# Softmax run maxima rebuilt as two segmented max scans with a masked carry fix-up, and the score reload in aggregate issued from one queue

A Trainium2 kernel in raw Bass, reviewed for correctness before it was run.

## The reference

~~~python
import numpy as np
import jax
import jax.numpy as jnp
def _softmax(x, axis=-1):
    return jax.nn.softmax(x, axis=axis)
def _gelu(x):
    return jax.nn.gelu(x, approximate=True)
def _silu(x):
    return jax.nn.silu(x)
def _sigmoid(x):
    return jax.nn.sigmoid(x)
def _layernorm(x, axis=-1, eps=1e-05):
    m = jnp.mean(x, axis=axis, keepdims=True)
    v = jnp.var(x, axis=axis, keepdims=True)
    return (x - m) / jnp.sqrt(v + eps)
def _scatter_add(tgt, idx, src, axis=0):
    return tgt.at[idx].add(src)
def _segment_sum(src, seg, n):
    return jax.ops.segment_sum(src, seg, n)
kernel_name = 'mk_gnn_resnorm_d1_gnn_r8_62e729'
def setup_inputs(seed: int=0):
    np.random.seed(seed)
    _w = jnp.asarray
    def _rec_inputs():
        import jax
        import jax.numpy as jnp
        _gk = jax.random.key(seed)
        x = 7.22e-05 + 1 * jax.random.normal(jax.random.fold_in(_gk, 1), (6250, 256), jnp.float32)
        src = jax.random.randint(jax.random.fold_in(_gk, 2), (200000,), 0, 6250, jnp.int32)
        dst = jnp.minimum((6250 * jax.random.uniform(jax.random.fold_in(_gk, 3), (200000,)) ** 2.0).astype(jnp.int32), 49999)
        _o = jnp.argsort(dst, stable=True)
        src = src[_o]
        dst = dst[_o]
        edge_attr_5 = jax.random.uniform(jax.random.fold_in(_gk, 11), (200000, 5), jnp.float32, 0.0, 99.9996)
        node_type_19 = jax.random.randint(jax.random.fold_in(_gk, 13), (6250,), 0, 19, jnp.int32)
        return (x, src, dst, edge_attr_5, node_type_19)
    x, src, dst, edge_attr_5, node_type_19 = _rec_inputs()
    def _L0_gnn_setup():
        import jax, jax.numpy as jnp
        import numpy as np
        N = 4096
        E = 16384
        IN = 256
        OUT = 256
        TD = 32
        H = 4
        T = 19
        PROJ = OUT - 2 * TD
        DK = (OUT - TD) // H
        SQRT_DK = float(np.sqrt(DK))
        LN_EPS = 1e-05
        def time_emb(t, w, b):
            return jnp.cos(jnp.log(t + 1.0)[:, None] * w[None, :] + b[None, :])
        def typed_linear(x, W, b, node_type):
            out = jnp.zeros((x.shape[0], W.shape[2]), x.dtype)
            for t in range(W.shape[0]):
                out = jnp.where((node_type == t)[:, None], x @ W[t] + b[t], out)
            return out
        def seg_softmax(att, idx, n):
            m = jax.ops.segment_max(att, idx, num_segments=n)
            e = jnp.exp(att - m[idx])
            s = jax.ops.segment_sum(e, idx, num_segments=n)
            return e / (s[idx] + 1e-16)
        key = jax.random.key(seed)
        ks = jax.random.split(key, 8)
        x = jax.random.normal(ks[0], (N, IN), jnp.float32)
        node_type = jax.random.randint(ks[1], (N,), 0, T, jnp.int32)
        edge_index = jax.random.randint(ks[2], (2, E), 0, N, jnp.int32)
        times = jax.random.uniform(ks[3], (E, 3), jnp.float32, 0.0, 100.0)
        edge_attr = jnp.concatenate([times, node_type[edge_index[0]][:, None].astype(jnp.float32), node_type[edge_index[1]][:, None].astype(jnp.float32)], axis=1)
        s = 0.02
        Wk = jax.random.normal(ks[4], (T, IN, PROJ), jnp.float32) * s
        Wq = jax.random.normal(ks[5], (T, IN, PROJ), jnp.float32) * s
        Wv = jax.random.normal(ks[6], (T, IN, PROJ), jnp.float32) * s
        bk = jnp.zeros((T, PROJ), jnp.float32)
        bq = jnp.zeros((T, PROJ), jnp.float32)
        bv = jnp.zeros((T, PROJ), jnp.float32)
        Wa = jax.random.normal(ks[7], (T, 2 * OUT, IN), jnp.float32) * s
        ba = jnp.zeros((T, IN), jnp.float32)
        gamma = jnp.ones((T, IN), jnp.float32)
        beta = jnp.zeros((T, IN), jnp.float32)
        w_time = jnp.asarray(1.0 / 10 ** np.linspace(0, 1.5, TD), jnp.float32)
        b_time = jnp.zeros((TD,), jnp.float32)
        return dict(x=x, node_type=node_type, edge_index=edge_index, edge_attr=edge_attr, Wk=Wk, bk=bk, Wq=Wq, bq=bq, Wv=Wv, bv=bv, Wa=Wa, ba=ba, gamma=gamma, beta=beta, w_time=w_time, b_time=b_time)
    _L0_gnn_all = _L0_gnn_setup()
    _L0_gnn_in = {k: v for k, v in _L0_gnn_all.items() if k in ('Wk', 'bk', 'Wq', 'bq', 'Wv', 'bv', 'Wa', 'ba', 'gamma', 'beta', 'w_time', 'b_time')}
    del _L0_gnn_all
    return {'x': x, 'src': src, 'dst': dst, 'edge_attr_5': edge_attr_5, 'node_type_19': node_type_19, 'L0_gnn_Wk': _L0_gnn_in['Wk'], 'L0_gnn_bk': _L0_gnn_in['bk'], 'L0_gnn_Wq': _L0_gnn_in['Wq'], 'L0_gnn_bq': _L0_gnn_in['bq'], 'L0_gnn_Wv': _L0_gnn_in['Wv'], 'L0_gnn_bv': _L0_gnn_in['bv'], 'L0_gnn_Wa': _L0_gnn_in['Wa'], 'L0_gnn_ba': _L0_gnn_in['ba'], 'L0_gnn_gamma': _L0_gnn_in['gamma'], 'L0_gnn_beta': _L0_gnn_in['beta'], 'L0_gnn_w_time': _L0_gnn_in['w_time'], 'L0_gnn_b_time': _L0_gnn_in['b_time']}
def reference(x, src, dst, edge_attr_5, node_type_19, L0_gnn_Wk, L0_gnn_bk, L0_gnn_Wq, L0_gnn_bq, L0_gnn_Wv, L0_gnn_bv, L0_gnn_Wa, L0_gnn_ba, L0_gnn_gamma, L0_gnn_beta, L0_gnn_w_time, L0_gnn_b_time):
    import jax
    import jax.numpy as jnp
    def _L0_gnn_ref(x, node_type, edge_index, edge_attr, Wk, bk, Wq, bq, Wv, bv, Wa, ba, gamma, beta, w_time, b_time):
        import jax, jax.numpy as jnp
        import numpy as np
        N = 4096
        E = 16384
        IN = 256
        OUT = 256
        TD = 32
        H = 4
        T = 19
        PROJ = OUT - 2 * TD
        DK = (OUT - TD) // H
        SQRT_DK = float(np.sqrt(DK))
        LN_EPS = 1e-05
        def time_emb(t, w, b):
            return jnp.cos(jnp.log(t + 1.0)[:, None] * w[None, :] + b[None, :])
        def typed_linear(x, W, b, node_type):
            out = jnp.zeros((x.shape[0], W.shape[2]), x.dtype)
            for t in range(W.shape[0]):
                out = jnp.where((node_type == t)[:, None], x @ W[t] + b[t], out)
            return out
        def seg_softmax(att, idx, n):
            m = jax.ops.segment_max(att, idx, num_segments=n)
            e = jnp.exp(att - m[idx])
            s = jax.ops.segment_sum(e, idx, num_segments=n)
            return e / (s[idx] + 1e-16)
        row, col = (edge_index[0], edge_index[1])
        n = x.shape[0]
        K = typed_linear(x, Wk, bk, node_type)
        Q = typed_linear(x, Wq, bq, node_type)
        V = typed_linear(x, Wv, bv, node_type)
        e0 = time_emb(edge_attr[:, 0], w_time, b_time)
        e1 = time_emb(edge_attr[:, 1], w_time, b_time)
        e2 = time_emb(edge_attr[:, 2], w_time, b_time)
        def edge_msgs(Kn, Qn, Vn, ek, eq):
            k = jnp.concatenate([Kn, ek], axis=1).reshape(-1, H, DK)
            q = jnp.concatenate([Qn, eq], axis=1).reshape(-1, H, DK)
            att = jnp.einsum('ehd,ed->eh', k, q.sum(axis=1)) / SQRT_DK
            v = jnp.concatenate([Vn, ek], axis=1).reshape(-1, H, DK)
            return (att, v)
        att, v = edge_msgs(K[row], Q[col], V[row], e1, e2)
        att_i, v_i = edge_msgs(K[col], Q[row], V[col], e2, e1)
        att = seg_softmax(att, col, n)
        att_i = seg_softmax(att_i, row, n)
        res = (v * att[:, :, None]).reshape(-1, H * DK)
        res = jnp.concatenate([res, e0], axis=1)
        res_i = (v_i * att_i[:, :, None]).reshape(-1, H * DK)
        res_i = jnp.concatenate([res_i, e0], axis=1)
        agg = jax.ops.segment_sum(res, col, num_segments=n) + jax.ops.segment_sum(res_i, row, num_segments=n)
        h = jnp.concatenate([agg, agg], axis=1)
        o = typed_linear(h, Wa, ba, node_type)
        y = o + x
        mu = y.mean(axis=-1, keepdims=True)
        var = y.var(axis=-1, keepdims=True)
        yn = (y - mu) / jnp.sqrt(var + LN_EPS)
        return yn * gamma[node_type] + beta[node_type]
    edge_index = jnp.stack([src, dst])
    x = _layernorm(x + _L0_gnn_ref(x, node_type_19, edge_index, edge_attr_5, L0_gnn_Wk, L0_gnn_bk, L0_gnn_Wq, L0_gnn_bq, L0_gnn_Wv, L0_gnn_bv, L0_gnn_Wa, L0_gnn_ba, L0_gnn_gamma, L0_gnn_beta, L0_gnn_w_time, L0_gnn_b_time), axis=-1)
    return x
_drawn_inputs = setup_inputs
def setup_inputs(seed=0):
    import zlib
    import numpy as np
    out = dict(_drawn_inputs(seed))
    spreads = {'L0_gnn_bk': (0.0, 0.8),
     'L0_gnn_bq': (0.0, 0.8),
     'L0_gnn_bv': (0.0, 0.8),
     'L0_gnn_ba': (0.0, 0.8),
     'L0_gnn_gamma': (1.0, 0.2),
     'L0_gnn_beta': (0.0, 0.1),
     'L0_gnn_b_time': (0.0, 0.1)}
    factors = {'L0_gnn_Wk': 8.0, 'L0_gnn_Wq': 8.0, 'L0_gnn_Wv': 8.0}
    for name, (base, spread) in spreads.items():
        noise = np.random.default_rng([zlib.crc32(name.encode()), seed]).standard_normal(out[name].shape)
        drawn = base * np.exp(spread * noise) if base else spread * noise
        out[name] = jnp.asarray(drawn.astype(out[name].dtype))
    for name, factor in factors.items():
        out[name] = (out[name] * factor).astype(out[name].dtype)
    return out
~~~

## The kernel before

This version passed the check below.

Parts that the change does not touch are left out, as marked.

~~~python
import math
from contextlib import ExitStack
import numpy as np
import concourse.bass as bass
from concourse import mybir
F32 = mybir.dt.float32
BF16 = mybir.dt.bfloat16
F16 = mybir.dt.float16
I32 = mybir.dt.int32
ALU = mybir.AluOpType
ACT = mybir.ActivationFunctionType
AX = mybir.AxisListType.X
P = 128
MAGIC = 12582912.0
LOW = -1.0e38
PAD_LO = 128.0
LN_EPS = 1e-05
class Sizes:
    def __init__(self, x, dst, Wk, Wa, w_time):
        self.N, self.IN = x.shape
        self.E = dst.shape[0]
        self.T, _, self.PROJ = Wk.shape
# ... lines 23 to 75 left out
class Scope:
# ... lines 77 to 79 left out
    def sb(self, name, shape, dt=F32):
        return self.ctx.enter_context(self.nc.sbuf_tensor(f"{self.tag}_{name}", shape, dt))
    def pb(self, name, shape=(P, 512), dt=F32):
        return self.ctx.enter_context(self.nc.psum_tensor(f"{self.tag}_{name}", list(shape), dt))
    def far(self, name, shape, dt=F32):
        return self.ctx.enter_context(self.nc.sbuf_tensor(f"{self.tag}_{name}", shape, dt, side="right"))
    def sem(self, name):
        self.held.append(self.nc.alloc_semaphore(f"{self.tag}_{name}"))
# ... lines 88 to 117 left out
def projection_weights(nc, k, S, w, Wk, bk, Wq, bq, Wv, bv):
    KO = S.QO + S.DK
# ... lines 120 to 127 left out
def group_nodes(nc, k, S, ntype, slots, w, *params):
    T, NO, CN, NTT, N = S.T, S.NO, S.CN, S.NTT, S.N
    RN = N - CN * P
    per = 512 // NO
    parts = [(t, min(t + per, T)) for t in range(0, T, per)]
    with ExitStack() as ctx:
# ... lines 134 to 154 left out
        NIN = 16 * ((CN > 0) + (RN > 0))
# ... lines 156 to 248 left out
def project(nc, k, S, x, w, table, joint):
    H, DK, PROJ, T, KC, B, NBT, N, IN = S.H, S.DK, S.PROJ, S.T, S.KC, S.B, S.NBT, S.N, S.IN
    TAIL = PROJ - (H - 1) * DK
    WN, QO = S.TW, S.QO
    RB = 4
    RK = 3
    with ExitStack() as ctx:
# ... lines 256 to 274 left out
        def _(pool):
# ... lines 276 to 285 left out
            for n in range(NBT):
                if n + RB - 1 < NBT:
                    gathers(n + RB - 1)
                for j in range(B):
                    pool.wait_ge(s_kv, n * B + j + 1)
                    pool.sem_inc(s_turn, 1)
                    nc.gpsimd.indirect_dma_start(table, bass.IndirectOffsetOnAxis(k.nodes[:, n * B + j:n * B + j + 1], 0), kv[n % RK][:, j, :], None,
                                                 bounds_check=last_node, oob_is_err=False).then_inc(s_sc[n % RK], 16)
        @block.tensor
        def _(pe):
# ... lines 296 to 330 left out
        def _(dve):
# ... lines 332 to 346 left out
            for n in range(NBT):
                types = tile_types(nc, k, S, nc.vector, n)
                if n >= RK:
                    dve.wait_ge(s_sc[n % RK], 16 * B * (n // RK))
                for j in range(B):
                    dve.wait_ge(s_p, n * B + j + 1)
                    nc.vector.tensor_tensor(kv[n % RK][:, j, :], pP[j][:, 0:WN], flat[:, bass.ds(types[j] * WN, WN)], ALU.add).then_inc(s_kv, 1)
def sort_edges(nc, k, S, src, dst, edge_attr, recs, otile1, bys, far, e, table, w_time, b_time):
    CT, SG, NO = S.CT, S.SG, S.NO
# ... lines 356 to 369 left out
def count_owners(nc, k, S, src, dst, edge_attr, recs, own, piece, inval, ln, ramp_hi, oh_lo, oh_hi, base):
    CT, CE, REST, SG, NO, NT = S.CT, S.CE, S.REST, S.SG, S.NO, S.NT
    NG = CT // SG
    LN = S.LN
    TC = -(-NT // 4)
    assert TC <= 512
    with ExitStack() as ctx:
# ... lines 377 to 397 left out
        def _(sp):
            sp.wait_ge(s_c, 1)
            for d, a in enumerate((dst, src)):
                sp.dma_start(raw[:, d, 0:CE], a[0:CE * P].rearrange("(p c) -> p c", p=P)).then_inc(s_in, 16)
                if REST:
                    sp.dma_start(raw[0:REST, d, CE:CE + 1], a[CE * P:].unsqueeze(1)).then_inc(s_in, 16)
            sp.wait_ge(s_c, 2)
            sp.dma_start(ea[:, 0:CE, :], edge_attr[0:CE * P, :].rearrange("(p c) f -> p c f", p=P)).then_inc(s_ea, 16)
            if REST:
# ... lines 407 to 414 left out
        def _(act):
            act.wait_ge(s_ea, 32 if REST else 16)
            nc.scalar.activation(ln[:], ea[:, :, 0:3], ACT.Ln, bias=1.0)
        @block.gpsimd
# ... lines 419 to 423 left out
        def _(dve):
            link, _ = chain(dve, s_dve)
            nc.vector.memset(raw[:, :, CE:CT], 100 * P).then_inc(s_c, 1)
            nc.vector.memset(ea[:, CE:CT, :], 0.0).then_inc(s_c, 1)
            nc.vector.memset(zero[:], 0.0).then_inc(s_c, 1)
            link(nc.vector.memset(padrec[:], 0.0))
            nc.vector.memset(padrec[:, :, S.ONE:S.ONE + 1], 1.0)
# ... lines 431 to 434 left out
            link(nc.vector.tensor_copy(ramp_hi[:], bc(st[:, 0, :], 2, SG)))
            dve.wait_ge(s_in, 64 if REST else 32)
            link(nc.vector.tensor_copy(own[:], raw[:]))
            link(nc.vector.tensor_scalar(raw[:], raw[:], P - 1, None, ALU.bitwise_and))
# ... lines 439 to 451 left out
            link(nc.vector.tensor_copy(hs[:].rearrange("p l o -> p (l o)"), pH[:, 0:LN * NO]))
            nc.vector.tensor_reduce(tot[:], hs[:].rearrange("p l o -> p o l"), op=ALU.add, axis=AX).then_inc(s_hc, 1)
            dve.wait_ge(s_o, 1)
            starts(nc, S, k, link, st, sti, zero, junk, stc, base[:], hs, pO)
# ... lines 456 to 462 left out
        def _(pe):
            pe.wait_ge(s_c, 3)
            nc.tensor.matmul(pH[:, 0:LN * NO], zero[:, 0:P], zero[:], start=True, stop=True).then_inc(s_h, 1)
            with pe.Fori(0, NG // 2) as i:
                for par in range(2):
# ... lines 468 to 473 left out
            nc.tensor.matmul(pO[0][:, 0:NO], k.below[:], tot[:], start=True, stop=True)
            nc.tensor.matmul(pO[1][:, 0:NO], k.ones[:], tot[:], start=True, stop=True).then_inc(s_o, 1)
            pe.wait_ge(s_oc, 1)
            for n in range(4):
# ... lines 478 to 480 left out
def starts(nc, S, k, link, st, sti, zero, junk, stc, base, hs, pO):
    NO, LN = S.NO, S.LN
# ... lines 483 to 494 left out
def place_edges(nc, k, S, recs, otile1, bys, e, table, w_time, b_time, own, piece, inval, ln, ramp_hi, oh_lo, oh_hi, base):
    CT, SG, NO, NT, REC, LN = S.CT, S.SG, S.NO, S.NT, S.REC, S.LN
    NG = CT // SG
    U = 4
    LO = LN * NO
    HALF = LN // 2
    TC = -(-NT // 4)
    with ExitStack() as ctx:
# ... lines 503 to 546 left out
        PARTS = 52
        BL = NT // PARTS
        assert BL * PARTS == NT
        @block.sync
        def _(sp):
# ... lines 552 to 567 left out
            for c in range(PARTS):
                sp.wait_ge(s_addr, max(1, NG * c // PARTS))
                sp.dma_start(rows_of[:, c * BL:(c + 1) * BL, :], bc(none[:], 1, BL)).then_inc(s_clear, 16)
            sp.wait_ge(s_first, 1)
# ... lines 572 to 607 left out
        def _(pe):
# ... lines 609 to 614 left out
            def agree(g, u):
                n = U * g + u
                pe.wait_ge(s_tlo, n + 1)
                for b in range(2):
                    pe.wait_ge(s_m[b], n)
                    for t in range(HALF):
                        c = b * HALF + t
                        last = nc.tensor.matmul(pA[b][:, t, :], t_lo[:, u % 2, c, :], t_lo[:, u % 2, c, :], start=True, stop=True)
                    last.then_inc(s_a[b], 1)
            def look_up(g, par, u):
                d, n = u % 2, U * g + u
# ... lines 626 to 644 left out
            for d, of in enumerate((base[:].rearrange("p l o -> p (l o)"), prod[:, 0].rearrange("p l o -> p (l o)"))):
                nc.tensor.matmul(pC[d][:, 0:LO], k.ident[:], of, start=True, stop=True).then_inc(s_cnt[d], 1)
            transposes(0, 0, 0)
            agree(0, 0)
# ... lines 649 to 664 left out
            nc.tensor.matmul(ahead[0][:, 0:NO], k.below[:], tot[:], start=True, stop=True)
            nc.tensor.matmul(ahead[1][:, 0:NO], k.ones[:], tot[:], start=True, stop=True).then_inc(s_pre, 1)
            pe.wait_ge(s_ge, 1)
            flat = ge.rearrange("o b e -> o (b e)")
# ... lines 669 to 673 left out
        def _(dve):
            nc.vector.memset(none[:], 0.0).then_inc(s_none, 1)
            dve.wait_ge(s_none, 1)
            nc.vector.memset(none[:, S.SC + S.H:S.SC + S.H + 1], -1.0).then_inc(s_none, 1)
            nc.vector.memset(zero[:], 0.0)
            nc.vector.memset(prod[:, 0], 0.0).then_inc(s_zero, 1)
# ... lines 680 to 685 left out
            PER = 4
# ... lines 687 to 694 left out
            def earlier(n, u):
                for b in range(2):
                    dve.wait_ge(s_a[b], n + 1)
                    nc.vector.tensor_tensor(same[:, u % 2, b], pA[b][:], bc(quarter[:], 1, HALF), ALU.mult).then_inc(s_m[b], 1)
            for d in range(2):
                low_digits(d, 0, 0)
# ... lines 701 to 744 left out
            link(nc.vector.tensor_copy(hs.rearrange("p l o -> p (l o)"), pC[1][:, 0:LO]))
            nc.vector.tensor_reduce(tot[:], hs.rearrange("p l o -> p o l"), op=ALU.add, axis=AX).then_inc(s_tot, 1)
            dve.wait_ge(s_pre, 1)
            ahead = [pA[b][:].rearrange("p a e -> p (a e)") for b in range(2)]
            starts(nc, S, k, link, st, sti, zero, stj, stc, first, hs, ahead)
            nc.vector.tensor_copy(first_t[:].rearrange("p o l -> p l o"), first).then_inc(s_first, 1)
            for b in range(NT // P):
                last = nc.vector.tensor_scalar(ge[:, b, :], k.ramp[0:NO, :], float(b * P), stc[0:NO, 0:1], ALU.add, ALU.is_ge)
# ... lines 753 to 774 left out
def exchange(nc, k, S, e, table, recs, spill, mid, runs, bys):
    NT, G, DK, PROJ, TD, H, NO, N, RC, REC = S.NT, S.G, S.DK, S.PROJ, S.TD, S.H, S.NO, S.N, S.RC, S.REC
    NS = NT // G
    GW = S.GW
    KE = PROJ + TD
    VK = 2 * PROJ
    QT = DK - TD
    F3 = 3 * TD
    HG = G // 2
    XT = HG * F3
    RW = TD + S.TW + TD
    RB = TD + S.KW
    RQ = TD + S.QO
    R = 3
    PER = 12
    TAIL = NS - NS // PER * PER
    NOW = S.NOW
    assert TAIL >= 4
    with ExitStack() as ctx:
# ... lines 794 to 823 left out
        recs_v = recs[0:P * NT, :].rearrange("(p c) f -> p c f", p=P)
        def rounds(eng, step):
            with eng.Fori(0, NS // PER) as i:
                for j in range(PER):
# ... lines 828 to 831 left out
        def _(sp):
# ... lines 833 to 837 left out
            def step(n, i, j, left):
# ... lines 839 to 844 left out
                sp.wait_ge(s_att, n + 1)
                sp.dma_start(runs[:, bass.ds(n * G, G), :], at[h][:]).then_inc(s_as[h], 16)
                sp.wait_ge(s_sco, n + 1)
                sp.dma_start(mid[:, bass.ds(n * G + NOW, S.LATER), :], pb[q][:, NOW:G, :]).then_inc(s_mid[q], 16)
            rounds(sp, step)
            for h in range(2):
                sp.wait_ge(s_as[h], 16 * (NS // 2))
            for q in range(R):
                sp.wait_ge(s_v[q], 16 * (-(-(NS - q) // R)))
                sp.wait_ge(s_mid[q], 16 * (-(-(NS - q) // R)))
        @block.gpsimd
        def _(pool):
# ... lines 857 to 878 left out
            for q in range(R):
                pool.wait_ge(s_fwd[q], 16 * NOW * (-(-(NS - q) // R)))
        @block.scalar
        def _(act):
            def lows(n, i, j):
                q = ring(j, 6)
                act.wait_ge(s_rec[q], 16 * (turn_of(i, j, 6, PER) + 1))
                act.wait_ge(s_oh, n - 1 if not isinstance(n, int) else max(n - 1, 0))
                nc.scalar.activation(lob[ring(j, 2)][:], rec[q][:, :, S.LO], ACT.Copy).then_inc(s_lob, 1)
            def sources(n, i, j):
# ... lines 889 to 891 left out
            def owners(n, i, j):
# ... lines 893 to 896 left out
                nc.scalar.activation(pb[r][:, :, S.SC + H:S.SC + H + 1], rec[q][:, :, S.SRC:S.SRC + 1], ACT.Copy)
                nc.scalar.activation(at[h][:, :, H:H + 1], rec[q][:, :, S.OWN:S.OWN + 1], ACT.Copy).then_inc(s_own, 1)
            def whole_turns(n):
                act.wait_ge(s_sinv, n)
# ... lines 901 to 904 left out
            def gathered(n, j):
                h, q = ring(j, 2), ring(j, R)
                act.wait_ge(s_sco, n - 1 if not isinstance(n, int) else max(n - 1, 0))
                for t in range(G):
                    act.wait_ge(s_gat, n * G + t + 1)
# ... lines 910 to 959 left out
        def _(pe):
# ... lines 961 to 970 left out
            def angles(n):
                pe.wait_ge(s_ltc, n + 1)
                for u in range(2):
                    pe.wait_ge(s_fr[u], n)
                    nc.tensor.matmul(pU[u].rearrange("p t f -> p (t f)"), logT, blk[:, u * XT:(u + 1) * XT],
                                     start=True, stop=True).then_inc(s_u[u], 1)
            def gathers(n, j):
                _, tiles = nc.values_load_multi_w_load_instructions(
# ... lines 979 to 982 left out
                for t in range(G):
# ... lines 984 to 987 left out
                    nc.tensor.matmul(pG[t % 3][:, 0:GW], ohT[ring(j, 2)][:, t, :], flat[:, bass.ds(tiles[t] * GW, GW)],
                                     start=True, stop=True).then_inc(s_gat, 1)
            def step(n, i, j, left):
                if left >= 1:
# ... lines 992 to 1001 left out
        def _(dve):
# ... lines 1003 to 1018 left out
            def step(n, i, j, left):
# ... lines 1020 to 1042 left out
                link(nc.vector.tensor_tensor(rk, rk, bc(pQ[0][:], 2, H), ALU.mult))
                nc.vector.tensor_reduce(at[h][:, :, 0:H], rk, op=ALU.add, axis=AX).then_inc(s_att, 1)
                link(nc.vector.tensor_tensor(ck, ck, bc(pQ[1][:], 2, H), ALU.mult))
                nc.vector.tensor_reduce(pb[q][:, :, S.SC:S.SC + H], ck, op=ALU.add, axis=AX).then_inc(s_sco, 1)
                assert n_link[0] == 6
            own_one_hots(0, 0)
# ... lines 1049 to 1054 left out
class Early:
# ... lines 1056 to 1061 left out
    def loads(self, act):
        S, size = self.S, self.size
        for n in range(self.count):
            if n >= size:
                act.wait_ge(self.s_sc[n % size], 16 * S.LATER * (n // size))
            m = self.first + n
            self.nc.scalar.dma_start(self.pb[n % size][:], self.mid[:, m * S.G + S.NOW:(m + 1) * S.G, :]).then_inc(self.s_pb[n % size], 16)
    def forwards(self, pool):
        S, size = self.S, self.size
        last_slot = self.nc.gpsimd.to_reg(P * S.NT - 1)
        for n in range(self.count):
            pool.wait_ge(self.s_pb[n % size], 16 * (n // size + 1))
            pool.sem_inc(self.s_turn, 1)
            for t in range(S.LATER):
                forward(self.nc, S, self.pb[n % size], t, self.bys, last_slot).then_inc(self.s_sc[n % size], 16)
        for n in range(size):
            pool.wait_ge(self.s_sc[n], 16 * S.LATER * (self.count // size))
def softmax(nc, k, S, d, att_d, keys, alpha_d, mid=None, bys=None):
    TP, SPn, H, NT2 = S.TP, S.SP, S.H, S.NT2
    C = TP * P
    SCALE = 1.0 / math.sqrt(S.DK)
    with ExitStack() as ctx:
        s = Scope(nc, ctx, f"soft{d}")
        a = s.sb("a", [SPn, H, C])
        m = s.sb("m", [SPn, H, C])
        v = s.sb("v", [SPn, H, C])
        key = s.sb("key", [SPn, C + 2])
        run = s.sb("run", [SPn, C + 1])
        low = s.sb("low", [SPn, C])
        stop = s.sb("stop", [SPn, C])
        ends = s.sb("ends", [SPn, 2 + 1, H])
        keep = s.sb("keep", [H, 2, P])
        carry = s.sb("carry", [H, P + 2])
        cin = s.sb("cin", [SPn, H])
        zero = s.sb("zero", [P, P])
        pE = s.pb("pE")
        pF = s.pb("pF")
        s_in, s_a, s_dve, s_sub, s_exp, s_c, s_t, s_e, s_f, s_k, s_x = [
            s.sem(n) for n in ("in", "a", "dve", "sub", "exp", "c", "t", "e", "f", "k", "x")]
        early = Early(nc, s, S, mid, bys, 1, 8) if bys is not None else None
        block = ctx.enter_context(nc.Block())
        w = NT2 - SPn * TP
        NIN = 1 + 2 * (SPn > 1)
        @block.sync
        def _(sp):
            kv = keys.rearrange("t e -> (t e)")
            sp.wait_ge(s_k, 1)
            sp.dma_start(key[:, 1:C + 1], kv[0:SPn * C].rearrange("(p c) -> p c", p=SPn)).then_inc(s_in, 16)
            if SPn > 1:
                with nc.allow_non_contiguous_dma(reason="one word of each partition"):
                    sp.dma_start(key[1:SPn, 0:1], kv[0:SPn * C].rearrange("(p c) -> p c", p=SPn)[0:SPn - 1, C - 1:C]).then_inc(s_in, 16)
                    sp.dma_start(key[0:SPn - 1, C + 1:C + 2], kv[0:SPn * C].rearrange("(p c) -> p c", p=SPn)[1:SPn, 0:1]).then_inc(s_in, 16)
            for h in range(H):
                sp.dma_start(a[:, h, :].rearrange("p (t e) -> p t e", e=P),
                             att_d[0:SPn * TP, h, :].rearrange("(p t) e -> p t e", p=SPn)).then_inc(s_a, 16)
            for h in range(H):
                sp.wait_ge(s_exp, h + 1)
                sp.dma_start(alpha_d[0:SPn * TP, h, :].rearrange("(p t) e -> p t e", p=SPn),
                             a[:, h, :].rearrange("p (t e) -> p t e", e=P)).then_inc(s_x, 16)
            nz = 0
            while nz * P < w * H:
                rest = alpha_d[SPn * TP:NT2, :, :].rearrange("t h e -> (t h) e")
                r = min(P, w * H - nz * P)
                sp.dma_start(rest[nz * P:nz * P + r, :], zero[0:r, :]).then_inc(s_x, 16)
                nz += 1
            sp.wait_ge(s_x, 16 * (H + nz))
        @block.tensor
        def _(pe):
            for f in range(2):
                pe.wait_ge(s_c, f + 1)
                nc.tensor.transpose(pE[0:H, f * P:f * P + SPn], ends[:, f, :], k.ident[0:SPn, 0:SPn]).then_inc(s_t, 1)
            for n in range(2):
                pe.wait_ge(s_c, 3 + n)
                nc.tensor.transpose(pE[0:H, 0:SPn], ends[:, 2, :], k.ident[0:SPn, 0:SPn]).then_inc(s_t, 1)
                pe.wait_ge(s_e, n + 1)
                src = carry[:, 0:SPn] if n % 2 == 0 else carry[:, 2:SPn + 2]
                nc.tensor.transpose(pF[0:SPn, 0:H], src, k.ident[0:H, 0:H]).then_inc(s_f, 1)
        @block.gpsimd
        def _(pool):
# ... lines 1141 to 1143 left out
        def _(act):
            if early is not None:
                early.loads(act)
            for h in range(H):
                act.wait_ge(s_sub, h + 1)
                nc.scalar.activation(a[:, h, :], a[:, h, :], ACT.Exp, scale=SCALE).then_inc(s_exp, 1)
        @block.vector
        def _(dve):
            link, _ = chain(dve, s_dve)
            link(nc.vector.memset(zero[:], 0.0))
            link(nc.vector.memset(key[:, 0:1], -2.0))
            nc.vector.memset(key[:, C + 1:C + 2], -2.0).then_inc(s_k, 1)
            dve.wait_ge(s_in, 16 * NIN)
            link(nc.vector.tensor_tensor(run[:], key[:, 1:C + 2], key[:, 0:C + 1], ALU.is_equal))
            link(nc.vector.tensor_scalar(low[:], run[:, 0:C], -LOW, LOW, ALU.mult, ALU.add))
            link(nc.vector.tensor_scalar(stop[:], run[:, 1:C + 1], -1.0, 1.0, ALU.mult, ALU.add))
            for f, src in enumerate((low[:, 0:C], run[:, 1:C + 1])):
                link(nc.vector.tensor_reduce(cin[:, f:f + 1], src, op=ALU.min, axis=AX))
                nc.vector.tensor_copy(ends[:, f, :], cin[:, f:f + 1].broadcast_to([SPn, H])).then_inc(s_c, 1)
                dve.wait_ge(s_t, f + 1)
                link(nc.vector.tensor_copy(keep[:, f, 0:SPn], pE[0:H, f * P:f * P + SPn]))
            dve.wait_ge(s_a, 16 * H)
            def scans(n, back, data0, src, dst, form, first, op0, op1):
                def at(x):
                    return x[:, ::-1] if back else x
                for h in range(H):
                    last = nc.vector.tensor_tensor_scan(at(dst[:, h, :]), at(data0), at(src[:, h, :]), first, op0, op1)
                link(last)
                link(nc.vector.memset(carry[:], first))
                edge = 0 if back else C - 1
                nc.vector.tensor_copy(ends[:, 2, :], dst[:, :, edge]).then_inc(s_c, 1)
                dve.wait_ge(s_t, 3 + n)
                nc.vector.tensor_tensor_scan(at(carry[:, 1:SPn + 1]), at(keep[:, form, 0:SPn]), at(pE[0:H, 0:SPn]), first, op0, op1).then_inc(s_e, 1)
                dve.wait_ge(s_f, n + 1)
                link(nc.vector.tensor_copy(cin[:], pF[0:SPn, 0:H]))
                for h in range(H):
                    last = nc.vector.tensor_tensor_scan(at(dst[:, h, :]), at(data0), at(src[:, h, :]), cin[:, h:h + 1], op0, op1)
                link(last)
            def last_of_run(n):
                for h in range(H):
                    last = nc.vector.tensor_tensor(m[:, h, :], m[:, h, :], stop[:], ALU.mult)
                link(last)
                scans(n, True, run[:, 1:C + 1], m, v, 1, 0.0, ALU.mult, ALU.add)
            scans(0, False, low[:], a, m, 0, LOW, ALU.add, ALU.max)
            last_of_run(1)
            for h in range(H):
                nc.vector.tensor_tensor(a[:, h, :], a[:, h, :], v[:, h, :], ALU.subtract).then_inc(s_sub, 1)
def to_runs(nc, k, S, s, d, crd, keys, att_d, load=None, mid=None, bys=None):
    NT, H, NB = S.NT, S.H, S.NB
    NK = -(-NB * 32 // P)
    att = s.sb("att", [P, NB * 32, H])
    key = s.sb("key", [P, NB * 32])
    lo_i = s.sb("lo_i", [P, NT], I32)
    keyT = s.sb("keyT", [P, NK, P])
    attT = s.sb("attT", [P, NB, P])
    pA = [s.pb(f"pA{n}", [P, 4, P]) for n in range(2)]
    pK = [s.pb(f"pK{n}", [P, 4, P]) for n in range(2)]
    s_r, s_dve, s_sp, s_key, s_t, s_c, s_kt, s_kc, s_o = [s.sem(n) for n in ("r", "dve", "sp", "key", "t", "c", "kt", "kc", "o")]
    early = Early(nc, s, S, mid, bys, 0, 4) if bys is not None else None
    block = s.ctx.enter_context(nc.Block())
# ... lines 1204 to 1208 left out
    def _(sp):
        if load is not None:
            sp.dma_start(crd[:], load).then_inc(s_r, 16)
        for n, bs in enumerate(keyed):
            sp.wait_ge(s_kc, n + 1)
# ... lines 1214 to 1216 left out
        for n, bs in enumerate(loads):
            sp.wait_ge(s_c, n + 1)
            sp.dma_start(v[:, bs[0]:bs[0] + len(bs), :], attT[:, bs[0]:bs[0] + len(bs), :]).then_inc(s_o, 16)
        sp.wait_ge(s_o, 16 * (NK + len(loads)))
    @block.vector
    def _(dve):
        if load is not None:
            dve.wait_ge(s_r, 16)
        if NB * 32 > NT:
            nc.vector.memset(key[:, NT:NB * 32], -1.0)
            nc.vector.memset(att[:, NT:NB * 32, :], 0.0)
        nc.vector.tensor_copy(key[:, 0:NT], crd[:, :, H]).then_inc(s_key, 1)
        nc.vector.tensor_copy(att[:, 0:NT, :], crd[:, :, 0:H]).then_inc(s_sp, 1)
        link, _ = chain(dve, s_dve)
        link(nc.vector.tensor_copy(lo_i[:], crd[:, :, H]))
# ... lines 1232 to 1235 left out
    def _(pe):
# ... lines 1237 to 1244 left out
        for n, bs in enumerate(loads):
            if n >= 2:
                pe.wait_ge(s_c, n - 1)
            for j, b in enumerate(bs):
                last = nc.tensor.transpose(pA[n % 2][:, j, :], att[:, b * 32:(b + 1) * 32, :].rearrange("p t h -> p (t h)"), k.ident[:])
            last.then_inc(s_t, 1)
    @block.gpsimd
    def _(pool):
# ... lines 1253 to 1255 left out
    def _(act):
# ... lines 1257 to 1263 left out
        for n, bs in enumerate(loads):
            act.wait_ge(s_t, n + 1)
            nc.scalar.activation(attT[:, bs[0]:bs[0] + len(bs), :], pA[n % 2][:, 0:len(bs), :], ACT.Copy).then_inc(s_c, 1)
def weights(nc, k, S, d, alpha_d, al, tiles=None, of=None, mid=None, bys=None):
    NB, H = S.NB, S.H
    with ExitStack() as ctx2:
# ... lines 1270 to 1283 left out
        def _(pe):
            pe.wait_ge(s_i, 16)
            for n, bs in enumerate(loads):
                if n >= 2:
                    pe.wait_ge(s_c, n - 1)
                for j, b in enumerate(bs):
                    last = nc.tensor.transpose(pA[n % 2][:, j, :], alT[:, b, :], k.ident[:])
                last.then_inc(s_t, 1)
        @block.gpsimd
        def _(pool):
# ... lines 1294 to 1296 left out
        def _(act):
            if early is not None:
                early.loads(act)
            for n, bs in enumerate(loads):
                act.wait_ge(s_t, n + 1)
                nc.scalar.activation(al[:, bs[0] * 32:(bs[-1] + 1) * 32, :].rearrange("p t h -> p (t h)"),
                                     pA[n % 2][:, 0:len(bs), :].rearrange("p b e -> p (b e)"), ACT.Copy).then_inc(s_c, 1)
def aggregate(nc, k, S, s2, d, rows_v, head, al, total, crd=None, mid=None, bys=None):
    NT, G, DK, H, VW, NO = S.NT, S.G, S.DK, S.H, S.VW, S.NO
    NS = NT // G
    AW = VW + H
    HG = G // 2
    row = [s2.sb(f"row{n}", [P, G, AW]) for n in range(4)]
    WT = G if bys is not None else G - 2
# ... lines 1311 to 1314 left out
    SETS = 1 if bys is not None else 2
# ... lines 1316 to 1320 left out
    SKIP = S.AHEAD if bys is not None else 0
    if bys is not None:
        pb = [s2.sb(f"pb{n}", [P, S.LATER, S.RC]) for n in range(4)]
        s_pb, s_sc = [[s2.sem(f"{n}{j}") for j in range(4)] for n in ("pb", "sc")]
        s_turn = s2.sem("turn")
        s_f = s2.sem("f")
        pF = [s2.pb(f"pF{n}", [P, G, H]) for n in range(4)]
    def rounds(eng, step):
        with eng.Fori(0, NS // 4 - 1) as i:
            for j in range(4):
                step(4 * i + j, j, i, 4)
        for j in range(4):
            step(NS - 4 + j, j, NS // 4 - 1, 3 - j)
    def load(eng, n, j):
        eng.dma_start(row[j][:, :, 0:VW], rows_v[:, bass.ds(n * G, G), 0:VW]).then_inc(s_v[j], 16)
    def scores(eng, parts):
        v = bys.rearrange("(c p) f -> p c f", p=P)
        for a in (NT // 8 * n for n in parts):
            eng.dma_start(crd[:, a:a + NT // 8, :], v[:, a:a + NT // 8, S.SC:S.SC + H + 1]).then_inc(s_x, 16)
    @block.gpsimd
    def _(pool):
        if bys is not None:
            last_slot = nc.gpsimd.to_reg(P * S.NT - 1)
            with pool.Fori(0, (NS - SKIP) // 4) as i:
                for j in range(4):
                    pool.wait_ge(s_pb[j], 16 * (i + 1))
                    pool.sem_inc(s_turn, 1)
                    for t in range(S.LATER):
                        forward(nc, S, pb[j], t, bys, last_slot).then_inc(s_sc[j], 16)
        else:
            def step(n, j, i, left):
                pool.wait_ge(s_v[j], 16 * (i + 1))
                r = row[j][:, WT:G, head:head + H * DK].rearrange("p t (h f) -> p t h f", h=H)
                nc.gpsimd.tensor_tensor(r, r, bc(al[:, bass.ds(n * G + WT, G - WT), :], 3, DK), ALU.mult).then_inc(s_wp, 1)
            rounds(pool, step)
    @block.sync
    def _(sp):
        for n in range(2 if bys is not None else 4):
            load(nc.sync, n, n)
        if bys is not None:
            with sp.Fori(0, (NS - SKIP) // 4) as i:
                for j in range(4):
                    sp.wait_ge(s_sc[j], 16 * S.LATER * i)
                    sp.dma_start(pb[j][:], mid[:, bass.ds((4 * i + j + SKIP) * G + S.NOW, S.LATER), :]).then_inc(s_pb[j], 16)
            for j in range(4):
                sp.wait_ge(s_sc[j], 16 * S.LATER * ((NS - SKIP) // 4))
            scores(nc.sync, range(0, 4))
            sp.wait_ge(s_x, 16 * 8)
        else:
            def step(n, j, i, left):
                if left >= 4:
                    sp.wait_ge(s_p, (n + 2) * HG)
                    load(nc.sync, n + 4, j)
            rounds(sp, step)
    @block.tensor
    def _(pe):
        def step(n, j, i, left):
            h = j % 2
            pe.wait_ge(s_oh, n + 1)
            pe.wait_ge(s_w, n + 1)
            pe.wait_ge(s_al, n + 1)
            if bys is None:
# ... lines 1383 to 1392 left out
    def _(act):
        def step(n, j, i, left):
            h = j % 2
            nc.scalar.activation(neg[h][:], k.lo[:, bass.ds(n * G, G)], ACT.Copy, scale=-1.0).then_inc(s_neg, 1)
            if bys is not None:
                nc.scalar.activation(pF[j][:], al[:, bass.ds(n * G, G), :], ACT.Copy).then_inc(s_f, 1)
            nc.scalar.activation(row[j][:, :, VW:AW], al[:, bass.ds(n * G, G), :], ACT.Copy).then_inc(s_al, 1)
            act.wait_ge(s_neg, n + 1)
            for t in range(G):
                last = nc.scalar.activation(off[:, t, :], k.ramp[:], ACT.Abs, bias=neg[h][:, t:t + 1])
            last.then_inc(s_off, 1)
            act.wait_ge(s_off, n + 1)
            act.wait_ge(s_p, n * HG)
            if bys is not None and left >= 2:
                load(nc.scalar, n + 2, (j + 2) % 4)
            nc.scalar.activation(oh[h][:], off[:], ACT.Relu, bias=1.0, scale=-1.0).then_inc(s_oh, 1)
        rounds(act, step)
        if bys is not None:
            for j in range(4):
                act.wait_ge(s_sc[j], 16 * S.LATER * ((NS - SKIP) // 4))
            scores(nc.scalar, range(4, 8))
    @block.vector
    def _(dve):
        nc.vector.memset(den[:, 0:1], 0.0).then_inc(s_p, HG)
        nc.vector.memset(den[:, 1:2], 0.0).then_inc(s_add, SETS * HG)
        def weigh(n, j, i):
            dve.wait_ge(s_v[j], 16 * (i + 1))
            r = row[j][:, 0:WT, head:head + H * DK].rearrange("p t (h f) -> p t h f", h=H)
            if bys is not None:
                dve.wait_ge(s_f, n + 1)
                factor = pF[j][:]
            else:
                factor = al[:, bass.ds(n * G, WT), :]
            nc.vector.tensor_tensor(r, r, bc(factor, 3, DK), ALU.mult).then_inc(s_w, 1)
        def add(n, j):
            _, tiles = nc.values_load_multi_w_load_instructions(
# ... lines 1429 to 1442 left out
        rounds(dve, step)
        dve.wait_ge(s_add, NS * HG + SETS * HG)
        link, _ = chain(dve, s_den)
        sums = total[:].rearrange("p (o f) -> p o f", f=AW)
# ... lines 1447 to 1457 left out
def store_sums(nc, k, S, total, joint, W, Wa, ba, b3, ones3):
    OUT, NO, N, OC = S.OUT, S.NO, S.N, S.OC
    AW = S.VW + S.H
    t = total[:].rearrange("p (o f) -> p o f", f=AW)
    with ExitStack() as ctx:
# ... lines 1463 to 1470 left out
        def _(sp):
# ... lines 1472 to 1475 left out
            sp.dma_start(joint[(NO - 1) * P:N, 0:OUT], t[0:S.LAST, NO - 1, 0:OUT]).then_inc(s_o, 16)
            sp.wait_ge(s_o, 32 if NO > 1 else 16)
        @block.scalar
        def _(act):
# ... lines 1480 to 1497 left out
def output(nc, k, S, W, joint, b3, ones3, gamma, beta, out):
    T, OUT, IN, B, NBT, N, OC = S.T, S.OUT, S.IN, S.B, S.NBT, S.N, S.OC
    RB = 4
    with ExitStack() as ctx:
# ... lines 1502 to 1524 left out
        def _(sp):
            for j, of in enumerate((gamma, beta)):
                sp.dma_start(par[:, :, j * IN:(j + 1) * IN], bc(of, 0, P)).then_inc(s_par, 16)
            for h in range(2):
                sp.wait_ge(s_sc[h], 16 * B * ((NBT + 1 - h) // 2))
        @block.gpsimd
        def _(pool):
# ... lines 1532 to 1541 left out
            for n in range(NBT):
# ... lines 1543 to 1546 left out
                for j in range(B):
                    nc.gpsimd.indirect_dma_start(out, bass.IndirectOffsetOnAxis(k.nodes[:, n * B + j:n * B + j + 1], 0), z[n % 2][:, j, :], None,
                                                 bounds_check=last_node, oob_is_err=False).then_inc(s_sc[n % 2], 16)
        @block.tensor
        def _(pe):
# ... lines 1552 to 1562 left out
            for n in range(NBT):
# ... lines 1564 to 1569 left out
                for j in range(B):
# ... lines 1571 to 1576 left out
                    nc.tensor.matmul(pP[h][j // 2][:, j % 2, :], ones3[:], b3[:, bass.ds(types[j] * IN, IN)],
                                     start=False, stop=True).then_inc(s_p, 1)
        @block.scalar
        def _(act):
# ... lines 1581 to 1605 left out
        def _(dve):
# ... lines 1607 to 1610 left out
            for m in range(NBT + 1):
# ... lines 1612 to 1639 left out
                if n >= 0:
                    if n >= 2:
                        dve.wait_ge(s_sc[n % 2], 16 * B * (n // 2))
                    for j in range(B):
                        last = nc.vector.tensor_scalar(z[n % 2][:, j, :], v[:, j, :], mean[:, 1, j:j + 1], inv[:, 1, j:j + 1], ALU.add, ALU.mult)
# ... lines 1645 to 1653 left out
def gnn_resnorm(nc, x, src, dst, edge_attr_5, node_type_19, Wk, bk, Wq, bq, Wv, bv, Wa, ba, gamma, beta, w_time, b_time, out):
    Scope.held = []
    S = Sizes(x, dst, Wk, Wa, w_time)
    slots = nc.dram_tensor("slots", [P * S.NTT, 1], I32, kind="Internal").ap()
    joint = nc.dram_tensor("joint", [S.N, S.OUT + S.IN], F32, kind="Internal").ap()
    table = nc.dram_tensor("table", [S.N, S.TW], F32, kind="Internal").ap()
    recs = nc.dram_tensor("recs", [2 * P * S.NT, S.REC], F32, kind="Internal").ap()
    spill = nc.dram_tensor("spill", [P, S.NT, S.VW], F32, kind="Internal").ap()
    mid = nc.dram_tensor("mid", [P, S.NT, S.RC], F32, kind="Internal").ap()
    bys = nc.dram_tensor("bys", [P * S.NT, S.RC], F32, kind="Internal").ap()
    runs = nc.dram_tensor("runs", [P, S.NT, S.H + 1], F32, kind="Internal").ap()
    otile1 = nc.dram_tensor("otile1", [1, S.NT], I32, kind="Internal").ap()
    keys = [nc.dram_tensor(f"keys{d}", [S.NT2, P], F32, kind="Internal").ap() for d in range(2)]
    att = [nc.dram_tensor(f"att{d}", [S.NT2, S.H, P], F32, kind="Internal").ap() for d in range(2)]
    alpha = [nc.dram_tensor(f"alpha{d}", [S.NT2, S.H, P], F32, kind="Internal").ap() for d in range(2)]
    with ExitStack() as ctx:
# ... lines 1670 to 1692 left out
        with ExitStack() as ctx2:
# ... lines 1694 to 1701 left out
            AW = S.VW + S.H
# ... lines 1703 to 1723 left out
            with ExitStack() as ctx3:
# ... lines 1725 to 1732 left out
                W = k.acc0[:, 0:S.OC * S.T * S.IN].rearrange("p (c t n) -> p c t n", c=S.OC, t=S.T)
# ... lines 1734 to 1740 left out
_INS = ["x", "src", "dst", "edge_attr_5", "node_type_19", "L0_gnn_Wk", "L0_gnn_bk", "L0_gnn_Wq", "L0_gnn_bq", "L0_gnn_Wv",
        "L0_gnn_bv", "L0_gnn_Wa", "L0_gnn_ba", "L0_gnn_gamma", "L0_gnn_beta", "L0_gnn_w_time", "L0_gnn_b_time"]
def kernel(**inputs):
# ... lines 1744 to 1747 left out
    for name in _INS:
        a = np.ascontiguousarray(inputs[name])
        arrays[f"in_{name}"] = a
        args.append(nc.dram_tensor(f"in_{name}", a.shape, mybir.dt.from_np(a.dtype), kind="ExternalInput").ap())
    out = nc.dram_tensor("out_x", inputs["x"].shape, F32, kind="ExternalOutput").ap()
# ... lines 1753 to 1756 left out
~~~

## The change

The softmax stage needs the maximum of every run of equal keys at each slot. The new version takes a forward and then a backward segmented running max. It replaces the second pass of scans with one `scalar_tensor_tensor` per head, which adds the carried value through precomputed `head` and `tail` masks. Loads of the four heads get their own semaphores, so the first scan can start before all heads have arrived. The mask scans also fill the time in which TensorE transposes the partition summaries, and `aggregate` now reloads all scores from the sync queue.

~~~diff
--- before.py
+++ after.py
@@ -1087,18 +1087,21 @@
         v = s.sb("v", [SPn, H, C])
         key = s.sb("key", [SPn, C + 2])
         run = s.sb("run", [SPn, C + 1])
         low = s.sb("low", [SPn, C])
-        stop = s.sb("stop", [SPn, C])
+        back = s.sb("back", [SPn, C])
+        head = s.sb("head", [SPn, C])
+        tail = s.sb("tail", [SPn, C])
         ends = s.sb("ends", [SPn, 2 + 1, H])
         keep = s.sb("keep", [H, 2, P])
         carry = s.sb("carry", [H, P + 2])
         cin = s.sb("cin", [SPn, H])
         zero = s.sb("zero", [P, P])
         pE = s.pb("pE")
         pF = s.pb("pF")
-        s_in, s_a, s_dve, s_sub, s_exp, s_c, s_t, s_e, s_f, s_k, s_x = [
-            s.sem(n) for n in ("in", "a", "dve", "sub", "exp", "c", "t", "e", "f", "k", "x")]
+        s_in, s_dve, s_sub, s_exp, s_c, s_t, s_e, s_f, s_k, s_x = [
+            s.sem(n) for n in ("in", "dve", "sub", "exp", "c", "t", "e", "f", "k", "x")]
+        s_a = [s.sem(f"a{h}") for h in range(H)]
         early = Early(nc, s, S, mid, bys, 1, 8) if bys is not None else None
         block = ctx.enter_context(nc.Block())
         w = NT2 - SPn * TP
         NIN = 1 + 2 * (SPn > 1)
@@ -1112,9 +1115,9 @@
                     sp.dma_start(key[1:SPn, 0:1], kv[0:SPn * C].rearrange("(p c) -> p c", p=SPn)[0:SPn - 1, C - 1:C]).then_inc(s_in, 16)
                     sp.dma_start(key[0:SPn - 1, C + 1:C + 2], kv[0:SPn * C].rearrange("(p c) -> p c", p=SPn)[1:SPn, 0:1]).then_inc(s_in, 16)
             for h in range(H):
                 sp.dma_start(a[:, h, :].rearrange("p (t e) -> p t e", e=P),
-                             att_d[0:SPn * TP, h, :].rearrange("(p t) e -> p t e", p=SPn)).then_inc(s_a, 16)
+                             att_d[0:SPn * TP, h, :].rearrange("(p t) e -> p t e", p=SPn)).then_inc(s_a[h], 16)
             for h in range(H):
                 sp.wait_ge(s_exp, h + 1)
                 sp.dma_start(alpha_d[0:SPn * TP, h, :].rearrange("(p t) e -> p t e", p=SPn),
                              a[:, h, :].rearrange("p (t e) -> p t e", e=P)).then_inc(s_x, 16)
@@ -1155,38 +1158,38 @@
             nc.vector.memset(key[:, C + 1:C + 2], -2.0).then_inc(s_k, 1)
             dve.wait_ge(s_in, 16 * NIN)
             link(nc.vector.tensor_tensor(run[:], key[:, 1:C + 2], key[:, 0:C + 1], ALU.is_equal))
             link(nc.vector.tensor_scalar(low[:], run[:, 0:C], -LOW, LOW, ALU.mult, ALU.add))
-            link(nc.vector.tensor_scalar(stop[:], run[:, 1:C + 1], -1.0, 1.0, ALU.mult, ALU.add))
-            for f, src in enumerate((low[:, 0:C], run[:, 1:C + 1])):
-                link(nc.vector.tensor_reduce(cin[:, f:f + 1], src, op=ALU.min, axis=AX))
+            link(nc.vector.tensor_scalar(back[:], run[:, 1:C + 1], -LOW, LOW, ALU.mult, ALU.add))
+            for f, src in enumerate((low, back)):
+                link(nc.vector.tensor_reduce(cin[:, f:f + 1], src[:], op=ALU.min, axis=AX))
                 nc.vector.tensor_copy(ends[:, f, :], cin[:, f:f + 1].broadcast_to([SPn, H])).then_inc(s_c, 1)
+            link(nc.vector.tensor_tensor_scan(head[:], low[:], low[:], 0.0, ALU.min, ALU.min))
+            link(nc.vector.tensor_tensor_scan(tail[:, ::-1], back[:, ::-1], back[:, ::-1], 0.0, ALU.min, ALU.min))
+            for f in range(2):
                 dve.wait_ge(s_t, f + 1)
                 link(nc.vector.tensor_copy(keep[:, f, 0:SPn], pE[0:H, f * P:f * P + SPn]))
-            dve.wait_ge(s_a, 16 * H)
-            def scans(n, back, data0, src, dst, form, first, op0, op1):
+            def highest(n, flip, same, reach, src, dst):
                 def at(x):
-                    return x[:, ::-1] if back else x
+                    return x[:, ::-1] if flip else x
                 for h in range(H):
-                    last = nc.vector.tensor_tensor_scan(at(dst[:, h, :]), at(data0), at(src[:, h, :]), first, op0, op1)
+                    if n == 0:
+                        dve.wait_ge(s_a[h], 16)
+                    last = nc.vector.tensor_tensor_scan(at(dst[:, h, :]), at(same[:]), at(src[:, h, :]), LOW, ALU.add, ALU.max)
                 link(last)
-                link(nc.vector.memset(carry[:], first))
-                edge = 0 if back else C - 1
+                link(nc.vector.memset(carry[:], LOW))
+                edge = 0 if flip else C - 1
                 nc.vector.tensor_copy(ends[:, 2, :], dst[:, :, edge]).then_inc(s_c, 1)
                 dve.wait_ge(s_t, 3 + n)
-                nc.vector.tensor_tensor_scan(at(carry[:, 1:SPn + 1]), at(keep[:, form, 0:SPn]), at(pE[0:H, 0:SPn]), first, op0, op1).then_inc(s_e, 1)
+                nc.vector.tensor_tensor_scan(at(carry[:, 1:SPn + 1]), at(keep[:, n, 0:SPn]), at(pE[0:H, 0:SPn]), LOW, ALU.add, ALU.max).then_inc(s_e, 1)
                 dve.wait_ge(s_f, n + 1)
                 link(nc.vector.tensor_copy(cin[:], pF[0:SPn, 0:H]))
                 for h in range(H):
-                    last = nc.vector.tensor_tensor_scan(at(dst[:, h, :]), at(data0), at(src[:, h, :]), cin[:, h:h + 1], op0, op1)
+                    last = nc.vector.scalar_tensor_tensor(out=dst[:, h, :], in0=reach[:], scalar=cin[:, h:h + 1], in1=dst[:, h, :],
+                                                          op0=ALU.add, op1=ALU.max)
                 link(last)
-            def last_of_run(n):
-                for h in range(H):
-                    last = nc.vector.tensor_tensor(m[:, h, :], m[:, h, :], stop[:], ALU.mult)
-                link(last)
-                scans(n, True, run[:, 1:C + 1], m, v, 1, 0.0, ALU.mult, ALU.add)
-            scans(0, False, low[:], a, m, 0, LOW, ALU.add, ALU.max)
-            last_of_run(1)
+            highest(0, False, low, head, a, m)
+            highest(1, True, back, tail, m, v)
             for h in range(H):
                 nc.vector.tensor_tensor(a[:, h, :], a[:, h, :], v[:, h, :], ALU.subtract).then_inc(s_sub, 1)
 def to_runs(nc, k, S, s, d, crd, keys, att_d, load=None, mid=None, bys=None):
     NT, H, NB = S.NT, S.H, S.NB
@@ -1332,12 +1335,8 @@
         for j in range(4):
             step(NS - 4 + j, j, NS // 4 - 1, 3 - j)
     def load(eng, n, j):
         eng.dma_start(row[j][:, :, 0:VW], rows_v[:, bass.ds(n * G, G), 0:VW]).then_inc(s_v[j], 16)
-    def scores(eng, parts):
-        v = bys.rearrange("(c p) f -> p c f", p=P)
-        for a in (NT // 8 * n for n in parts):
-            eng.dma_start(crd[:, a:a + NT // 8, :], v[:, a:a + NT // 8, S.SC:S.SC + H + 1]).then_inc(s_x, 16)
     @block.gpsimd
     def _(pool):
         if bys is not None:
             last_slot = nc.gpsimd.to_reg(P * S.NT - 1)
@@ -1361,11 +1360,13 @@
             with sp.Fori(0, (NS - SKIP) // 4) as i:
                 for j in range(4):
                     sp.wait_ge(s_sc[j], 16 * S.LATER * i)
                     sp.dma_start(pb[j][:], mid[:, bass.ds((4 * i + j + SKIP) * G + S.NOW, S.LATER), :]).then_inc(s_pb[j], 16)
+            v = bys.rearrange("(c p) f -> p c f", p=P)
             for j in range(4):
                 sp.wait_ge(s_sc[j], 16 * S.LATER * ((NS - SKIP) // 4))
-            scores(nc.sync, range(0, 4))
+            for a in range(0, NT, NT // 8):
+                sp.dma_start(crd[:, a:a + NT // 8, :], v[:, a:a + NT // 8, S.SC:S.SC + H + 1]).then_inc(s_x, 16)
             sp.wait_ge(s_x, 16 * 8)
         else:
             def step(n, j, i, left):
                 if left >= 4:
@@ -1406,12 +1407,8 @@
             if bys is not None and left >= 2:
                 load(nc.scalar, n + 2, (j + 2) % 4)
             nc.scalar.activation(oh[h][:], off[:], ACT.Relu, bias=1.0, scale=-1.0).then_inc(s_oh, 1)
         rounds(act, step)
-        if bys is not None:
-            for j in range(4):
-                act.wait_ge(s_sc[j], 16 * S.LATER * ((NS - SKIP) // 4))
-            scores(nc.scalar, range(4, 8))
     @block.vector
     def _(dve):
         nc.vector.memset(den[:, 0:1], 0.0).then_inc(s_p, HG)
         nc.vector.memset(den[:, 1:2], 0.0).then_inc(s_add, SETS * HG)
~~~

## The check

The check is the build for the chip, then a run in the instruction-level simulator with its race detector on. The run must end, and the outputs must be finite and agree with the reference within bounds. The ways it can end:

A. it passes
B. a data race: two accesses to the same memory (SBUF, PSUM or DRAM) that nothing orders, a PSUM bank conflict among them
C. a semaphore race: a wait that different increments can meet, or an increment or clear that is not ordered with a wait and can change what the wait sees
D. deadlock or hang: instructions wait on each other for ever, whether the build finds the cycle, the simulator stops, or the run times out
E. NaN or inf turns up in an output or on the way
F. wrong values: finite, but they differ from the reference by more than the check allows
G. a read of memory that was never written or still holds another tile's data, or an access out of bounds
H. the build refuses the kernel: no space, an operand or instruction that the hardware rules do not allow, or a check of the builder such as low-precision accumulation
I. the chip stops the program with an error

## The review, before the run

**Least trusted place: `pE` between the two summary transposes and the `keep` copies.**
- Before, one loop did reduce, copy to `ends[:, f, :]`, wait `s_t`, and a linked copy to `keep[:, f]`. The second `s_c` increment therefore came after VectorE had read `pE` for f=0, and TensorE's second transpose was ordered behind that read.
- Now both `ends` copies increment `s_c` to 2 before any read of `pE`. TensorE passes `pe.wait_ge(s_c, 1)` and `pe.wait_ge(s_c, 2)` and runs both transposes with nothing from VectorE between them.
- VectorE then executes `dve.wait_ge(s_t, f + 1)` with f=0, that is `s_t >= 1`, and reads `pE[0:H, 0:SPn]`.
- The f=1 transpose writes `pE[0:H, P:P + SPn]`. The columns differ, but `pE` is one 128x512 fp32 tensor, so both lie in one 2 KiB bank, and partitions 0..3 are the same quadrant.
- The Trainium skill's PSUM page says that two engines in one bank and quadrant collide even at disjoint columns, and that a guard must be by bank.
- No semaphore orders this pair. `s_t >= 1` proves only the first transpose, and TensorE waits for nothing that follows the `keep` read until `s_c >= 3`.
- The `head` and `tail` scans probably take long enough that the second transpose has finished. That is timing, not order. Waiting for `s_t >= 2` before either copy would close it.
- A checker that judges by order and by bank reports this. One that judges by bytes or by actual overlap does not.

**Other orders in softmax, found safe.**
- The n=0 transpose into `pE` needs `s_c >= 3`, which follows both linked `keep` copies.
- The n=1 transpose needs `s_c >= 4`. That increment follows `s_f >= 1`, which follows the carry scan's `s_e`, so the read of `pE` is done.
- `carry` and `ends[:, 2, :]` are rewritten only after `s_t` or `s_f` shows TensorE finished with them.
- Counts match: `s_c` reaches 4, `s_t` 4, `s_e` 2 and `s_f` 2, and every wait is covered.
- Each `s_a[h]` gets 16 and is waited at 16 before head h is scanned.
- `cin[:, 0:1]` and `cin[:, 1:2]` are disjoint, and `cin` is overwritten only after the transposes.
- The in-place `scalar_tensor_tensor` reads and writes `dst` with the same pattern, after a linked scan.

**Values.**
- `low` is exactly 0 inside a run and -1e38 at a break. `back` is the same for the next slot.
- `head` is the prefix minimum of `low` and `tail` the suffix minimum of `back`. Each is 0 only where the slot is joined to the neighbouring partition.
- The carry is `max(keep + state, edge)`, so it passes a partition only when all of it is one run.
- `carry[:, 0:SPn]` and `carry[:, 2:SPn + 2]` are the right shifts, and the outer columns hold LOW.
- `m` does not decrease within a run, so the backward max gives the run maximum, the value the old code picked out.
- The most negative sum is -2e38, which is finite in fp32. No NaN arises.

**`aggregate`.** All eight reloads of `crd` now follow the sync engine's waits for every `s_sc[j]`. The total on `s_x` is still 8 x 16 = 128, equal to the wait. ScalarE loses only its tail work. Nothing visible reads `crd` in this stage.

**Build.**
- `stop` is replaced by `back`, `head` and `tail`, a net gain of two `[SPn, C]` fp32 tensors. If C is about 1664, that is about 13 KiB per partition.
- The outer allocations are not all visible, and softmax for direction 0 also holds eight `pb` buffers, so space is a real but smaller doubt.
- There are three more semaphores per call. Reversed views and scan operands resemble forms used before. All operands start at partition 0, and the carry scan has one PSUM input.

The arithmetic and the remaining counts close. The missing order on the `pE` bank does not.

Chances: A 37%, B 47%, C 2%, D 2%, E 1%, F 3%, G 1%, H 6%, I 1%.

Forecast: B

## The result

The version failed with a data race.

~~~text
PsumBankConflict: PSUM bank conflict (core 0): DVE READ(soft0_pE) and the earlier PE WRITE(soft0_pE) both use PSUM bank 0, partitions 0-31, and nothing orders them: the earlier instruction is PE instruction #24710 and engine DVE is only synchronized with PE instructions through #24709. Two engines may not access one 2048-byte PSUM bank within the same 32-partition quadrant at the same time, reads included and whether or not their bytes overlap (here partitions 0-3 on PE and 0-3 on DVE): the bank is one single-ported RAM per partition and the hardware does not arbitrate. On trn2 the NEFF runs to completion and NRT reports TRAINIUM_NC_ERROR_TYPE_PSUM_COLLISION (NRT_EXEC_COMPLETED_WITH_ERR, code 1004), a colliding read can return corrupted data and a colliding Activation or DVE write is mostly dropped; measured for every pairing of a PE write, an Activation read or write and a DVE read or write in one block, clean across quadrants and across banks. Order the two with a semaphore wait, or put them on different banks. (neuron-cc's scheduler fences such pairs, in a pass concourse does not run; Tile serializes the accesses to each PSUM bank.)
Prior Instruction I-10478 :  PE Matmult wait:S[soft0_c]>=2 out=[dt.float32@soft0_pE_set+128:[[512, 4], [1, 128]]] in=[dt.float32@kept_ident_set:[[128, 128], [1, 128]], dt.float32@soft0_ends_set+4:[[12, 128], [1, 4]]] start_tensor_calc=True stop_tensor_calc=True is_transpose=True tile_size=(128, 32) tile_position=(0, 0)  update:S[soft0_t]++1
Current Instruction I-10670 : DVE TensorCopy wait:S[soft0_t]>=1 out=[dt.float32@soft0_keep_set:[[256, 4], [1, 128]]] in=[dt.float32@soft0_pE_set:[[512, 4], [1, 128]]]  update:S[soft0_dve]++1
~~~

## The repair

A later version passed the same check. Against the failing version:

~~~diff
--- before.py
+++ after.py
@@ -1159,20 +1159,20 @@
             dve.wait_ge(s_in, 16 * NIN)
             link(nc.vector.tensor_tensor(run[:], key[:, 1:C + 2], key[:, 0:C + 1], ALU.is_equal))
             link(nc.vector.tensor_scalar(low[:], run[:, 0:C], -LOW, LOW, ALU.mult, ALU.add))
             link(nc.vector.tensor_scalar(back[:], run[:, 1:C + 1], -LOW, LOW, ALU.mult, ALU.add))
             for f, src in enumerate((low, back)):
                 link(nc.vector.tensor_reduce(cin[:, f:f + 1], src[:], op=ALU.min, axis=AX))
                 nc.vector.tensor_copy(ends[:, f, :], cin[:, f:f + 1].broadcast_to([SPn, H])).then_inc(s_c, 1)
             link(nc.vector.tensor_tensor_scan(head[:], low[:], low[:], 0.0, ALU.min, ALU.min))
             link(nc.vector.tensor_tensor_scan(tail[:, ::-1], back[:, ::-1], back[:, ::-1], 0.0, ALU.min, ALU.min))
+            dve.wait_ge(s_t, 2)
             for f in range(2):
-                dve.wait_ge(s_t, f + 1)
                 link(nc.vector.tensor_copy(keep[:, f, 0:SPn], pE[0:H, f * P:f * P + SPn]))
             def highest(n, flip, same, reach, src, dst):
                 def at(x):
                     return x[:, ::-1] if flip else x
                 for h in range(H):
                     if n == 0:
                         dve.wait_ge(s_a[h], 16)
                     last = nc.vector.tensor_tensor_scan(at(dst[:, h, :]), at(same[:]), at(src[:, h, :]), LOW, ALU.add, ALU.max)
                 link(last)
~~~

## Why

**The fault.** The change splits one loop over `f` into two. Before, each trip ran these steps in order:
- reduce;
- copy into `ends[:, f, :]`, incrementing `s_c`;
- `dve.wait_ge(s_t, f + 1)`;
- the linked copy from `pE` into `keep[:, f, 0:SPn]`.

The second `s_c` increment therefore came after VectorE's read of `pE` for f=0. TensorE's second transpose waits on `pe.wait_ge(s_c, f + 1)` with f=1, so it could not write `pE` until that read was done. The old `s_c` handshake was also the guard for the bank.

In the failing version the first loop holds only the reduce and the `ends` copy. `s_c` reaches 2 before VectorE has read anything from `pE`. The `head` and `tail` scans follow, and a second loop does `dve.wait_ge(s_t, f + 1)` and the `keep` copies.

**How the message arises.**
1. TensorE passes `s_c >= 1` and writes `pE[0:H, 0:SPn]`, raising `s_t` to 1.
2. TensorE passes `s_c >= 2` and writes `pE[0:H, P:P + SPn]`. This is the tool's prior instruction: `wait:S[soft0_c]>=2`, output at `soft0_pE_set+128`.
3. VectorE's f=0 copy waits only for `S[soft0_t]>=1` and reads `soft0_pE_set` from column 0. This is the current instruction.

A value of 1 on `s_t` proves the first transpose and nothing after it. The tool says the same: DVE "is only synchronized with PE instructions through #24709", and the write is #24710. In the other direction, nothing makes #24710 wait for the read.

The columns are disjoint, 0–127 against 128–255. But `pE` is 512 fp32 columns, 2048 bytes, which is one bank, and both accesses use partitions 0–3. That is one bank and one quadrant, which the checker treats as a conflict.

**The repair.** It adds `dve.wait_ge(s_t, 2)` ahead of the second loop and drops the per-trip wait. Both transposes must now complete before the first `keep` copy, and the value 2 also covers the f=1 copy. The next TensorE write to `pE` waits for `s_c >= 3`, an increment that VectorE issues after both linked copies, so the far side was already ordered. This is a real order between the two engines, not a way of quieting the checker. The two scans can still run while the transposes proceed.

**What has nothing to do with it.** The following are unchanged by the repair, and the repaired version passed:
- the per-head `s_a` semaphores;
- the `scalar_tensor_tensor` fix-up;
- the new mask arithmetic and the extra SBUF tensors;
- the reload of `crd` from the sync queue alone.

**Not settled.** The message names only `soft0`. The calls of `softmax` and the body of `chain` are left out, so whether another call would have raised the same finding is not shown. Placing the f=1 transpose in a different bank should also remove the conflict (not run). Nothing shows whether the two accesses ever overlapped in simulated time; the finding rests on missing order.

## On a chip

It could do harm: the Trainium skill's PSUM page says that a TensorE write and a VectorE read in one bank and quadrant at the same time raise `PSUM_COLLISION` (status 1004) and can return wrong data, even at disjoint columns, and the tool message says the same. Whether it would happen here depends on timing: the code puts two scans over `C` elements between the second `s_c` increment and the read, which makes an overlap less likely but orders nothing, and no chip run is shown.

## The review in hindsight

The review was right, and it named the exact pair the tool reported: the f=1 transpose against the f=0 `keep` copy. The deciding step was comparing the position of the second `s_c` increment before and after the split, and then asking what `s_t >= 1` proves: "`s_t >= 1` proves only the first transpose". It then applied the bank rule instead of comparing columns. It also gave the fix that the repair uses.

It was less firm than its own argument. It left 37% on a pass, because "One that judges by bytes or by actual overlap does not" report the pair. The tool judges by order and by bank, as the cited PSUM rule would have it.

One statement went beyond the printed code. The build paragraph says that softmax "for direction 0 also holds eight `pb` buffers", but the calls that pass `bys` are in left-out lines. This did not affect the forecast.

## What to carry to other kernels

When a loop that alternates "signal, wait, read" is split so that all signals go out first, list what each old signal was also protecting; a producer's wait may have been the only thing that held its next write behind the consumer's last read. For PSUM, compare bank and 32-partition quadrant, not columns: several small results packed into one bank and quadrant need every write finished before the first read, or, for each, a handshake that also holds the next write back until the read is done. Where one in-order engine raises a semaphore by 1 per instruction, a wait for count n proves nothing about the instructions after the first n, and unrelated work placed between write and read is not an order.
